# Early load of the second batch into a spare buffer, and a rebalanced schedule for the first batch

A Trainium2 kernel in raw Bass, reviewed for correctness before it was run.

## The reference

~~~python
import numpy as np
import jax
import jax.numpy as jnp
def _softmax(x, axis=-1):
    return jax.nn.softmax(x, axis=axis)
def _gelu(x):
    return jax.nn.gelu(x, approximate=True)
def _silu(x):
    return jax.nn.silu(x)
def _sigmoid(x):
    return jax.nn.sigmoid(x)
def _layernorm(x, axis=-1, eps=1e-05):
    m = jnp.mean(x, axis=axis, keepdims=True)
    v = jnp.var(x, axis=axis, keepdims=True)
    return (x - m) / jnp.sqrt(v + eps)
def _scatter_add(tgt, idx, src, axis=0):
    return tgt.at[idx].add(src)
def _segment_sum(src, seg, n):
    return jax.ops.segment_sum(src, seg, n)
kernel_name = 'mk_recurrent_d1_jaxref_r4_177763'
def setup_inputs(seed: int=0):
    np.random.seed(seed)
    _w = jnp.asarray
    def _L0_attn_setup():
        import jax, jax.numpy as jnp
        import numpy as np
        D_INNER = 512
        D_STATE = 16
        DT_RANK = 128
        BATCH = 2
        SEQLEN = 512
        key = jax.random.key(seed)
        ks = jax.random.split(key, 5)
        x = jax.random.normal(ks[0], (BATCH, SEQLEN, D_INNER), dtype=jnp.float32)
        x_proj_w = jax.random.normal(ks[1], (DT_RANK + 2 * D_STATE, D_INNER), dtype=jnp.float32) * (1.0 / np.sqrt(D_INNER))
        dt_proj_w = jax.random.normal(ks[2], (D_INNER, DT_RANK), dtype=jnp.float32) * (1.0 / np.sqrt(DT_RANK))
        dt_proj_b = jax.random.normal(ks[3], (D_INNER,), dtype=jnp.float32) * 0.1
        a_init = jnp.broadcast_to(jnp.arange(1, D_STATE + 1, dtype=jnp.float32)[None, :], (D_INNER, D_STATE))
        A_log = jnp.log(a_init)
        D_param = jnp.ones((D_INNER,), dtype=jnp.float32)
        return {'x': x, 'x_proj_w': x_proj_w, 'dt_proj_w': dt_proj_w, 'dt_proj_b': dt_proj_b, 'A_log': A_log, 'D_param': D_param}
    _L0_attn_in = _L0_attn_setup()
    def _L0_ffn_setup():
        import jax, jax.numpy as jnp
        import numpy as np
        N, S, D = (8, 512, 512)
        O = 512
        E = 8
        K = 2
        key = jax.random.key(seed)
        ks = jax.random.split(key, 5)
        scale_in = 1.0 / np.sqrt(D)
        x = jax.random.normal(ks[0], (N, S, D), dtype=jnp.float32)
        gate_w = jax.random.uniform(ks[1], (D, E), dtype=jnp.float32, minval=-scale_in, maxval=scale_in)
        gate_b = jax.random.uniform(ks[2], (E,), dtype=jnp.float32, minval=-scale_in, maxval=scale_in)
        expert_w = jax.random.uniform(ks[3], (E, D, O), dtype=jnp.float32, minval=-scale_in, maxval=scale_in)
        expert_b = jax.random.uniform(ks[4], (E, O), dtype=jnp.float32, minval=-scale_in, maxval=scale_in)
        return {'x': x, 'gate_w': gate_w, 'gate_b': gate_b, 'expert_w': expert_w, 'expert_b': expert_b}
    _L0_ffn_in = _L0_ffn_setup()
    _d = {'L0_attn_x': _L0_attn_in['x'], 'L0_attn_x_proj_w': _L0_attn_in['x_proj_w'], 'L0_attn_dt_proj_w': _L0_attn_in['dt_proj_w'], 'L0_attn_dt_proj_b': _L0_attn_in['dt_proj_b'], 'L0_attn_A_log': _L0_attn_in['A_log'], 'L0_attn_D_param': _L0_attn_in['D_param'], 'L0_ffn_gate_w': _L0_ffn_in['gate_w'], 'L0_ffn_gate_b': _L0_ffn_in['gate_b'], 'L0_ffn_expert_w': _L0_ffn_in['expert_w'], 'L0_ffn_expert_b': _L0_ffn_in['expert_b']}
    _x0 = _d['L0_attn_x']
    _d['L0_attn_x'] = jax.random.normal(jax.random.fold_in(jax.random.key(seed), 1), (16, 512, 512), dtype=_x0.dtype)
    del _x0
    return _d
def reference(L0_attn_x, L0_attn_x_proj_w, L0_attn_dt_proj_w, L0_attn_dt_proj_b, L0_attn_A_log, L0_attn_D_param, L0_ffn_gate_w, L0_ffn_gate_b, L0_ffn_expert_w, L0_ffn_expert_b):
    def _L0_attn_ref(x, x_proj_w, dt_proj_w, dt_proj_b, A_log, D_param):
        import jax, jax.numpy as jnp
        import numpy as np
        D_INNER = 512
        D_STATE = 16
        DT_RANK = 128
        BATCH = 2
        SEQLEN = 512
        dt_rank = dt_proj_w.shape[1]
        d_state = A_log.shape[1]
        x_dbl = jnp.einsum('bld,kd->blk', x, x_proj_w)
        delta_un = x_dbl[..., :dt_rank]
        Bm = x_dbl[..., dt_rank:dt_rank + d_state]
        Cm = x_dbl[..., dt_rank + d_state:]
        delta = jax.nn.softplus(jnp.einsum('blr,dr->bld', delta_un, dt_proj_w) + dt_proj_b)
        A = -jnp.exp(A_log)
        delta_a_exp = jnp.exp(jnp.einsum('bld,dn->bldn', delta, A))
        delta_b_x = jnp.einsum('bld,bln,bld->bldn', delta, Bm, x)
        dae_t = jnp.moveaxis(delta_a_exp, 1, 0)
        dbx_t = jnp.moveaxis(delta_b_x, 1, 0)
        C_t = jnp.moveaxis(Cm, 1, 0)
        def step(state, inp):
            dae, dbx, c = inp
            state = dae * state + dbx
            y = jnp.einsum('bdn,bn->bd', state, c)
            return (state, y)
        init = jnp.zeros((x.shape[0], x.shape[2], d_state), dtype=x.dtype)
        _, ys = jax.lax.scan(step, init, (dae_t, dbx_t, C_t))
        y = jnp.moveaxis(ys, 0, 1)
        return y + x * D_param
    def _L0_ffn_ref(x, gate_w, gate_b, expert_w, expert_b):
        import jax, jax.numpy as jnp
        import numpy as np
        N, S, D = (8, 512, 512)
        O = 512
        E = 8
        K = 2
        gate_logits = jnp.einsum('nsd,de->nse', x, gate_w) + gate_b
        _, top_idx = jax.lax.top_k(gate_logits, K)
        all_out = jax.nn.relu(jnp.einsum('nsd,edo->nseo', x, expert_w) + expert_b)
        sel = jnp.take_along_axis(all_out, top_idx[..., None], axis=2)
        return sel.mean(axis=2)
    x = L0_attn_x
    xn = _layernorm(x, axis=-1)
    s = _L0_attn_ref(xn, L0_attn_x_proj_w, L0_attn_dt_proj_w, L0_attn_dt_proj_b, L0_attn_A_log, L0_attn_D_param)
    g = _silu(_L0_ffn_ref(xn, L0_ffn_gate_w, L0_ffn_gate_b, L0_ffn_expert_w, L0_ffn_expert_b))
    x = x + s * g
    return x
_drawn_inputs = setup_inputs
def setup_inputs(seed=0):
    import zlib
    import numpy as np
    out = dict(_drawn_inputs(seed))
    spreads = {'L0_attn_D_param': (1.0, 0.2)}
    factors = {}
    for name, (base, spread) in spreads.items():
        noise = np.random.default_rng([zlib.crc32(name.encode()), seed]).standard_normal(out[name].shape)
        drawn = base * np.exp(spread * noise) if base else spread * noise
        out[name] = jnp.asarray(drawn.astype(out[name].dtype))
    for name, factor in factors.items():
        out[name] = (out[name] * factor).astype(out[name].dtype)
    return out
~~~

## The kernel before

This version passed the check below.

Parts that the change does not touch are left out, as marked.

~~~python
from contextlib import ExitStack
import concourse.bass as bass
from concourse import mybir
ALU = mybir.AluOpType
ACT = mybir.ActivationFunctionType
AXIS = mybir.AxisListType
F32 = mybir.dt.float32
F32R = mybir.dt.float32r
U32 = mybir.dt.uint32
P = 128
LN_EPS = 1e-5
DA_BANKS = 3
AGAIN = 59
D_SLOTS = 4
DBX_PAIRS = 4
QUAD = 4
STEPS = {0: "Z1", 9: "Z2", 16: "NT0", 18: "NT1", 20: "NT2", 23: "NT3", 25: "NX0", 27: "NX1", 30: "Z3",
         37: "NK", 41: "NR", 43: "NS", 46: "NZ0"}
FIRST_STEPS = {0: "Z1", 9: "Z2", 21: "NT0", 23: "NT1", 25: "NT2", 27: "NT3", 29: "NX0", 31: "NX1", 33: "Z3",
               40: "NK", 45: "NR", 46: "NS", 50: "NZ0"}
LEAD_STEPS = ["NT0", "NT1", "NT2", "NT3", "NX0", "NX1", "NR", "NS", "NZ0", "NK"]
ORDER = list(STEPS.values())
COPY_AT = {6: "Z1", 15: "Z2", 22: "NT0", 24: "NT1", 25: "NT2", 28: "NT3", 31: "NX0", 34: "NX1", 37: "Z3",
           46: "NR", 48: "NS", 51: "NZ0"}
FIRST_COPY_AT = {6: "Z1", 15: "Z2", 27: "NT0", 29: "NT1", 31: "NT2", 33: "NT3", 35: "NX0", 37: "NX1", 39: "Z3",
                 51: "NR", 52: "NS", 56: "NZ0"}
DELTA_AT = {10: "Z1", 19: "Z2", 41: "Z3", 55: "NZ0"}
FIRST_DELTA_AT = {10: "Z1", 19: "Z2", 43: "Z3", 60: "NZ0"}
FRONT = {"sum": (2, 3, 4, 4), "mean": 5, "square": (5, 7, 10, 11), "root": 12, "step": (13, 14, 15),
         "apply": (16, 17, 18, 18), "gate": 34, "rank": 40}
FIRST_FRONT = {"sum": (9, 10, 11, 12), "mean": 13, "square": (13, 14, 15, 16), "root": 16, "step": (17, 18, 19),
               "apply": (19, 19, 20, 20), "gate": 37, "rank": 44}
XD_AT = {62: 0, 14: 1, 32: 2, 47: 3}
XD_ADD_AT = 1
POOL_C = (2, 2, 1, 0)
TILES = 15
TILE_AT = {j: i for i, j in enumerate((8, 11, 15, 18, 22, 26, 29, 33, 36, 40, 44, 47, 51, 54, 58))}
FIRST_TILE_AT = {14 + (i * 34) // 10: i for i in range(TILES)}
LAST_TILE_AT = {5 + (i * 34) // 10: i for i in range(TILES)}
TURN_LEAD = 4
EVAC_LAG = 1
RELU_LAG = 6
BUSY_UNITS = range(16, 35)
LOAD_LAG = EVAC_LAG
STORE_LAG = 1
ROWS_AT = (61, 63)
SEND_AT = (11, 11)
COPY_Y_AT = {26: 0, 41: 1, 57: 2, 8: 3}
SIG_AT = ((28, 29, 30), (43, 44, 45), (58, 59, 60), (9, 11, 12))
LAST_SIG_AT = ((27, 28, 29), (43, 44, 45), (47, 48, 49), (51, 53, 54))
FIRST_AT = {3: (0, 1), 4: (2,), 6: (3,)}
SECOND_AT = {5: (0,), 6: (1,), 8: (2, 3)}
SCATTER_AT = {11: (0, 1, 2), 12: (3, 4, 5), 13: (6, 7)}
FIRST_SCATTER_AT = {12: (0, 1, 2), 13: (3, 4, 5), 14: (6, 7)}
def build(nc, x, xw, dw, db, alog, dpar, gw, gb, ew, eb, out):
    B, T, D = x.shape
    R = dw.shape[0]
    N = alog.shape[2]
    E = gw.shape[1]
    DT, TT = D // P, T // P
    UNITS = DT * N
    NQ = N // QUAD
    QUADS = DT * NQ
    NPAIR = N // 2
    PROJ = R + 2 * N + E
    BLK = 2 * TT
    WRING = 3
    CONST = 5 + TILES + E
    CONST_P = CONST + E + 4
    ND = [QUAD - POOL_C[q % NQ] for q in range(QUADS)]
    DVE_C = sum(ND)
    POOL_QUADS = [q for q in range(QUADS) if POOL_C[q % NQ]]
    PQ = len(POOL_QUADS) // DT
    ctx = ExitStack()
    with ctx:
        def sb(name, shape, dt=F32):
            return ctx.enter_context(nc.sbuf_tensor(name, shape, dt))
        def psum(name, shape):
            return ctx.enter_context(nc.psum_tensor(name, shape, F32))
        def sem(name):
            return ctx.enter_context(nc.semaphore(name))
        bc_dram = nc.dram_tensor("bc_rows", (B, 2 * N * T), F32, kind="Internal").ap()
        xs_dram = [nc.dram_tensor(f"xs_rows{i}", (TILES * P, D), F32, kind="Internal").ap() for i in range(2)]
        ys_dram = [nc.dram_tensor(f"ys_rows{i}", (TILES * P, D), F32, kind="Internal").ap() for i in range(2)]
# ... lines 85 to 91 left out
        ones = sb("ones", [P, E])
        seg = sb("seg", [P, E * BLK])
        thr = sb("thr", [P, E])
        iota = sb("iota", [P, TILES])
# ... lines 96 to 104 left out
        w_sb = sb("w_sb", [P, WRING, DT, D])
        xn = sb("xn", [P, TT, D])
        stats = sb("stats", [P, TT, 6])
        mv = sb("mv", [P, TT, 2])
        eps = sb("eps", [P, 1])
        rstd = sb("rstd", [P, TT])
        newt = sb("newt", [P, TT])
        x_sum = sb("x_sum", [P, TT])
        x_neg = sb("x_neg", [P, TT])
        x_sq = sb("x_sq", [P, TT])
# ... lines 115 to 125 left out
        xD = sb("xD", [P, T])
        tok = sb("tok", [P, TT, PROJ])
        dbx = sb("dbx", [P, DBX_PAIRS, 2, T])
        p_sb = sb("p_sb", [P, D_SLOTS, T])
# ... lines 130 to 133 left out
        topf = sb("topf", [P, TT, 2])
        hot = sb("hot", [P, E + 1, BLK])
        place = sb("place", [P, E, BLK])
        tiles_own = sb("tiles_own", [P, E])
# ... lines 138 to 149 left out
        w_const = sem("w_const")
        x_in = sem("x_in")
        w_in = [sem(f"w_in{r}") for r in range(WRING)]
        b_in = [sem(f"b_in{q}") for q in range(NQ)]
# ... lines 154 to 160 left out
        zero_st = [sem("zero_st0"), sem("zero_st1")]
        sorted_st = sem("sorted_st")
        acc_in = [sem(f"acc_in{tt}") for tt in range(TT)]
        const_p = sem("const_p")
# ... lines 165 to 209 left out
        def from_start(count):
            return max(count, 0) if isinstance(count, int) else count
        def is_last(b):
            return isinstance(b, int) and b == B - 1
        def is_first(b):
            return isinstance(b, int) and b == 0
        def is_second(b):
            return isinstance(b, int) and b == 1
        def step_no(b, name):
            if b is None:
                return LEAD_STEPS.index(name)
            order = [s for s in ORDER if s[0] != "N"] if is_last(b) else ORDER
            return b * len(ORDER) + (len(LEAD_STEPS) + order.index(name))
        def next_step(b, name):
            return step_no(None, name) if is_first(b) else step_no(b - 1, name)
        def steps_at(b):
            return FIRST_STEPS if is_first(b) else STEPS
        def front_at(b):
            return FIRST_FRONT if is_first(b) else FRONT
        def tiles_at(b):
            return FIRST_TILE_AT if is_first(b) else LAST_TILE_AT if is_last(b) else TILE_AT
        def relus_at(b):
            return {j + RELU_LAG + (j in BUSY_UNITS): i for j, i in tiles_at(b).items()}
        def relus_before(b):
            return {} if is_first(b) else relus_at(b - 1)
        def copies_at(b):
            return FIRST_COPY_AT if is_first(b) else COPY_AT
        def deltas_at(b):
            return FIRST_DELTA_AT if is_first(b) else DELTA_AT
        def sig_at(b):
            return LAST_SIG_AT if is_last(b) else SIG_AT
        def delta_step(b, dt):
            return next_step(b, "NZ0") if dt == 0 else step_no(b, f"Z{dt}")
        def bank_of(j):
            return (j if j <= AGAIN else j - 1) % DA_BANKS
        def back(j):
            return next(i for i in range(1, UNITS) if bank_of((j - i) % UNITS) == bank_of(j))
        def on_dve(j):
            return j % QUAD < ND[j // QUAD]
        def dve_no(b, j):
            return b * DVE_C + (sum(ND[:j // QUAD]) + j % QUAD)
        def quad_no(b, q):
            return b * len(POOL_QUADS) + POOL_QUADS.index(q)
# ... lines 253 to 262 left out
            return b * (UNITS // 2) + k
        def tile_no(b, i):
            return b * TILES + i
        def in_ring(pair, par, i):
            return pair * TILES + (par * TILES + i) // 2
        block = ctx.enter_context(nc.Block())
        def over_batches(body):
            for b in range(B):
                body(b, b % 2, b // 2)
        @block.sync
        def _(sp):
            def load_x(b):
                if b > 0:
                    sp.wait_ge(proj_done, next_step(b - 1, "NT3") + 1)
                    sp.wait_ge(sorted_st, b * BLK * 16)
                sp.dma_start(xn[:], x[b].rearrange("(t p) d -> p t d", p=P)).then_inc(x_in, 16)
            def zero_rows(i):
                for t in range(0, TILES, TT):
                    n = min(TT, TILES - t)
                    sp.dma_start(xs_dram[i][t * P:(t + n) * P, :].rearrange("(t p) d -> p t d", p=P),
                                 acc[:, 0:n, :]).then_inc(zero_st[i], 16)
            def send_bc(b):
                sp.wait_ge(proj_used, next_step(b, "NS") + 1)
                sp.dma_start(bc_dram[bass.ds(b, 1), :].rearrange("a (r t) -> (a r) t", t=T),
                             bc_row[:]).then_inc(bc_out, 16)
            def load_bc(b, dst, row, n, done):
                src = bc_dram[bass.ds(b, 1), row * T:(row + n) * T].rearrange("a f -> (a f)").partition_broadcast(P)
                sp.dma_start(dst.rearrange("p n t -> p (n t)"), src).then_inc(done, 16)
            def load_b(b, q):
                load_bc(b, b_sb[:, q * QUAD:(q + 1) * QUAD, :], q * QUAD, QUAD, b_in[q])
# ... lines 293 to 296 left out
            def next_b(b, q):
                sp.wait_ge(dbx_ready, pair_no(b, 2 * (QUADS - NQ + q) + 1) + 1)
                load_b(b + 1, q)
            def next_c(b, q):
                sp.wait_ge(p_ready, dve_no(b, UNITS - N + q * QUAD + ND[q] - 1) + 1)
                load_c(b + 1, q)
            def next_cp(b, q):
                sp.wait_ge(pp_ready, quad_no(b, QUADS - NQ + q) + 1)
                load_cp(b + 1, q)
            def load_w(b, i):
                g = tile_no(b, i)
                sp.wait_ge(tiles_ready, b + 1)
                sp.wait_ge(z_done, from_start(g - WRING + 1))
                e = sp.value_load(expert_u[0:1, b % 2, i:i + 1], min_val=0, max_val=E - 1)
                sp.dma_start(w_sb[:, i % WRING], ew[bass.ds(e, 1)].rearrange("a (c k) o -> k (a c) o", k=P)
                             ).then_inc(w_in[i % WRING], 16)
            def load_xo(b, tt):
                sp.wait_ge(out_sum, from_start(b * TT + tt - 1))
                sp.dma_start(xo[:, tt % 2], x[b, tt * P:(tt + 1) * P, :]).then_inc(xo_in[tt % 2], 16)
            def store_out(b, tt):
                sp.wait_ge(out_sum, b * TT + tt + 1)
                sp.dma_start(out[b, tt * P:(tt + 1) * P, :], acc[:, tt]).then_inc(out_st[tt], 16)
            def load_first_rows(i):
                sp.wait_ge(sorted_st, BLK * 16)
                sp.dma_start(xs[:, i], xs_dram[0][i * P:(i + 1) * P, :]).then_inc(xs_in[i], 16)
            load_x(0)
            for dst, src in ((xwg_sb[:, :, 0:R + 2 * N], xw.rearrange("(c k) r -> k c r", k=P)), (dw_sb[:], dw),
                             (db_sb[:], db), (a_sb[:], alog), (dpar_sb[:], dpar),
                             (xwg_sb[:, :, R + 2 * N:], gw.rearrange("(c k) e -> k c e", k=P)),
                             (gb_sb[:], gb.rearrange("a e -> (a e)").partition_broadcast(P)),
                             (s_sb[0:E, 0, 0, :], eb), (s_sb[32:32 + E, 0, 0, :], eb)):
                sp.dma_start(dst, src).then_inc(w_const, 16)
            sp.wait_ge(acc_zero, 1)
            zero_rows(0)
            send_bc(0)
            sp.wait_ge(bc_out, 16)
            load_b(0, 0)
            for q in range(NQ):
                if q + 1 < NQ:
                    load_b(0, q + 1)
                load_c(0, q)
                if POOL_C[q]:
                    load_cp(0, q)
            load_w(0, 0)
            load_first_rows(0)
            load_first_rows(1)
            load_x(1)
            load_w(0, 1)
            zero_rows(1)
            for b in range(B):
                nxt = b < B - 1
                for i in range(TILES):
                    if b > 0 and i == 3:
                        load_xo(b - 1, 0)
                        if b > 1:
                            store_out(b - 2, 3)
                    if b > 0 and i == 6:
                        load_xo(b - 1, 1)
                    if i + 2 < TILES:
                        load_w(b, i + 2)
                    if b > 0:
                        if i == 0:
                            if b > 1:
                                load_xo(b - 2, 3)
                                store_out(b - 2, 2)
                        if i == 7:
                            store_out(b - 1, 0)
                        if i == 9:
                            load_xo(b - 1, 2)
                        if i == 11:
                            store_out(b - 1, 1)
                            if not nxt:
                                load_xo(b - 1, 3)
                    if nxt:
                        if i == SEND_AT[b > 0]:
                            send_bc(b + 1)
                        if i == 11:
                            sp.wait_ge(bc_out, (b + 2) * 16)
                            next_b(b, 0)
                        if i == 12:
                            next_b(b, 1)
                            next_c(b, 0)
                        if i == 13:
                            next_c(b, 1)
                            if b < B - 2:
                                load_x(b + 2)
                            next_b(b, 2)
                        if i == 14:
                            next_c(b, 2)
                            next_b(b, 3)
                            next_cp(b, 0)
                            load_w(b + 1, 0)
                            next_c(b, 3)
                            next_cp(b, 1)
                            load_w(b + 1, 1)
                            next_cp(b, 2)
                    elif i == 13:
                        store_out(b - 1, 2)
                        load_xo(b, 0)
            store_out(B - 2, 3)
            load_xo(B - 1, 1)
            for tt in range(TT):
                if tt + 2 < TT:
                    load_xo(B - 1, tt + 2)
                store_out(B - 1, tt)
            for tt in range(TT):
                sp.wait_ge(out_st[tt], B * 16)
        @block.gpsimd
        def _(pool):
# ... lines 406 to 415 left out
            for e in range(E):
                nc.gpsimd.memset(seg[:, e * BLK:e * BLK + 1], 0.0).then_inc(const_p, 1)
            nc.gpsimd.affine_select(out=ident[:], in_=ident[:], compare_op=ALU.not_equal, fill=1.0,
                                    base=0, pattern=[[-1, P]], channel_multiplier=1).then_inc(const_p, 1)
# ... lines 420 to 436 left out
            def times_c_quad(b, q):
# ... lines 438 to 443 left out
                nc.gpsimd.tensor_tensor(pp_sb[:, slot, 0:c], h_sb[:, slot, 0:c], c_sb[:, n:n + c, :],
                                        ALU.mult).then_inc(pp_ready, 1)
            def scatter(b, par, blks):
                if 0 in blks:
                    pool.wait_ge(rows_ready, b + 1)
# ... lines 449 to 451 left out
                for blk in blks:
                    nc.gpsimd.indirect_dma_start(
                        xs_dram[par], bass.IndirectOffsetOnAxis(ap=row_u[:, par, blk:blk + 1], axis=0),
                        xn[:, blk % TT, :], None).then_inc(sorted_st, 16)
            def gather_first(b, par, pair, tts):
                if 0 in tts:
                    pool.wait_ge(ys_out[0], in_ring(pair, par, TILES + 1) * 16)
                    pool.wait_ge(ys_out[1], in_ring(pair, par, TILES) * 16)
                if is_first(b):
                    pool.wait_ge(zero_st[1], 4 * 16)
                for tt in tts:
# ... lines 463 to 468 left out
                for tt in tts:
                    pool.wait_ge(acc_in[tt], b * 32 + 16)
                for tt in tts:
                    nc.gpsimd.indirect_dma_start(
                        acc[:, tt, :], None, ys_dram[par],
                        bass.IndirectOffsetOnAxis(ap=row_u[:, par, TT + tt:TT + tt + 1], axis=0),
                        compute_op=ALU.add).then_inc(acc_in[tt], 16)
            def batch(b, par, pair):
                before = pair if par else pair - 1
                for j in range(QUADS):
                    dbx_pair(b, 2 * j)
                    dbx_pair(b, 2 * j + 1)
                    if is_first(b) and j == 1:
                        scatter(0, 0, range(BLK))
                    if j - 2 in POOL_QUADS:
                        times_c_quad(b, j - 2)
                    elif j - 2 + QUADS in POOL_QUADS and not is_first(b):
                        times_c_quad(b - 1, j - 2 + QUADS)
                    if not is_first(b):
                        if j in FIRST_AT:
                            gather_first(b - 1, 1 - par, before, FIRST_AT[j])
                        if j in SECOND_AT:
                            gather_second(b - 1, 1 - par, SECOND_AT[j])
                    at = FIRST_SCATTER_AT if is_first(b) else SCATTER_AT
                    if not is_last(b) and j in at:
                        scatter(b + 1, 1 - par, at[j])
                    if is_last(b) and j == QUADS - 1:
                        gather_first(b, par, pair, range(TT))
            over_batches(batch)
            for q in (QUADS - 2, QUADS - 1):
                if q in POOL_QUADS:
                    times_c_quad(B - 1, q)
            gather_second(B - 1, 1, range(TT))
        @block.scalar
        def _(act):
            LN_PARTS = ("sum", "mean", "square0", "square1", "square2", "square3", "var", "log", "root", "root2", "error", "factor", "rstd", "shift")
            def ln_no(b, part):
                return 2 + (b - 1) * len(LN_PARTS) + LN_PARTS.index(part) + 1
            def ln_sum(b, tt):
                act.wait_ge(x_in, (b + 1) * 16)
                done = nc.scalar.activation(xn[:, tt, :], xn[:, tt, :], ACT.Copy, accum_out=x_sum[:, tt:tt + 1])
                if tt == TT - 1:
                    done.then_inc(ln_act, 1)
            def ln_mean(b):
                act.wait_ge(ln_act, ln_no(b, "sum"))
                nc.scalar.activation(x_neg[:], x_sum[:], ACT.Copy, scale=-1.0 / D).then_inc(ln_act, 1)
            def ln_square(b, tt):
                act.wait_ge(ln_act, ln_no(b, "square0") + tt - 1)
                act.wait_ge(hot_ready, b)
                nc.scalar.activation(tok[:].rearrange("p t r -> p (t r)")[:, 0:D], xn[:, tt, :], ACT.Square,
                                            bias=x_neg[:, tt:tt + 1], accum_out=x_sq[:, tt:tt + 1]).then_inc(ln_act, 1)
            def ln_rsqrt(b):
                act.wait_ge(ln_act, ln_no(b, "square3"))
                nc.scalar.activation(x_var[:], x_sq[:], ACT.Identity, scale=1.0 / D, bias=eps[:, 0:1]).then_inc(ln_act, 1)
                act.wait_ge(ln_act, ln_no(b, "var"))
                nc.scalar.activation(rstd[:], x_var[:], ACT.Ln).then_inc(ln_act, 1)
                act.wait_ge(ln_act, ln_no(b, "log"))
                nc.scalar.activation(rstd[:], rstd[:], ACT.Exp, scale=-0.5).then_inc(ln_act, 1)
            def ln_step(b, part):
                if part == 0:
                    act.wait_ge(ln_act, ln_no(b, "root"))
                    nc.scalar.activation(newt[:], rstd[:], ACT.Square).then_inc(ln_act, 1)
                    act.wait_ge(ln_act, ln_no(b, "root2"))
                    for tt in range(TT):
                        last = nc.scalar.activation(newt[:, tt:tt + 1], newt[:, tt:tt + 1], ACT.Copy,
                                                    scale=x_var[:, tt:tt + 1])
                    last.then_inc(ln_act, 1)
                if part == 1:
                    act.wait_ge(ln_act, ln_no(b, "error"))
                    nc.scalar.activation(newt[:], newt[:], ACT.Identity, scale=-0.5,
                                         bias=three_half[:, 0:1]).then_inc(ln_act, 1)
                    act.wait_ge(ln_act, ln_no(b, "factor"))
                    for tt in range(TT):
                        last = nc.scalar.activation(rstd[:, tt:tt + 1], rstd[:, tt:tt + 1], ACT.Copy,
                                                    scale=newt[:, tt:tt + 1])
                    last.then_inc(ln_act, 1)
                if part == 2:
                    act.wait_ge(ln_act, ln_no(b, "rstd"))
                    for tt in range(TT):
                        last = nc.scalar.activation(shift[:, tt:tt + 1], x_neg[:, tt:tt + 1], ACT.Copy,
                                                    scale=rstd[:, tt:tt + 1])
                    last.then_inc(ln_act, 1)
            def ln_root(b):
                act.wait_ge(bn_done, b * 6 + 2)
                nc.scalar.activation(rstd[:], mv[:, :, 1], ACT.Ln, bias=eps[:, 0:1]).then_inc(ln_act, 1)
                act.wait_ge(ln_act, b * 2 + 1)
                nc.scalar.activation(rstd[:], rstd[:], ACT.Exp, scale=-0.5).then_inc(ln_act, 1)
            def ln_apply(b, tt):
                if is_first(b):
                    act.wait_ge(bn_done, 6)
                else:
                    act.wait_ge(ln_act, ln_no(b, "shift"))
                nc.scalar.activation(xn[:, tt, :], xn[:, tt, :], ACT.Identity, scale=rstd[:, tt:tt + 1],
                                     bias=shift[:, tt:tt + 1]).then_inc(xn_ready, 1)
            def copy_t(b, par, dt, no):
                act.wait_ge(proj_done, no + 1)
                if dt == 0:
                    act.wait_ge(u_ready, from_start((b - 1) * DT))
                    act.wait_ge(xd_ready, from_start((b - 1) * DT))
                nc.scalar.activation(xT[:, par, dt, :], proj_ps[:], ACT.Copy).then_inc(proj_used, 1)
            def copy_tok(b, pair, no):
                act.wait_ge(proj_done, no + 1)
                act.wait_ge(hot_ready, b)
                nc.scalar.activation(tok[:, 2 * pair:2 * pair + 2, :],
                                     proj_ps[:, 0:2 * PROJ].rearrange("p (t r) -> p t r", r=PROJ),
                                     ACT.Copy).then_inc(proj_used, 1)
            def copy_dun(no):
                act.wait_ge(proj_done, no + 1)
                nc.scalar.activation(dun[:], proj_ps[:], ACT.Copy).then_inc(proj_used, 1)
            def copy_bc(b, no):
                act.wait_ge(proj_done, no + 1)
                act.wait_ge(bc_out, b * 16)
                nc.scalar.activation(bc_row[:], proj_ps[0:2 * N, :], ACT.Copy).then_inc(proj_used, 1)
            def softplus(b, dt, no, part):
                k = b * DT + dt
# ... lines 584 to 590 left out
                if part == 1:
                    act.wait_ge(sp_step, k * 2 + 1)
                    nc.scalar.activation(exp_part, exp_part, ACT.Exp, scale=-1.0).then_inc(sp_step, 1)
                if part == 2:
                    act.wait_ge(sp_step, k * 2 + 2)
                    nc.scalar.activation(exp_part, exp_part, ACT.Ln, bias=1.0).then_inc(sp_ready, 1)
            def keep_delta(b, dt):
                act.wait_ge(u_ready, b * DT + dt + 1)
                nc.scalar.activation(delta[:, dt % 2, :], proj_ps[:], ACT.Copy).then_inc(proj_used, 1)
            def times_d(b, par, dt):
                act.wait_ge(proj_used, next_step(b, f"NT{dt}") + 1)
                act.wait_ge(xd_used, b * DT + dt)
                nc.scalar.activation(xD[:], xT[:, par, dt, :], ACT.Copy,
                                     scale=dpar_sb[:, dt:dt + 1]).then_inc(xd_ready, 1)
            def da_unit(b, j):
                dt, n = j // N, j % N
# ... lines 607 to 609 left out
                r = back(j)
                before, of = (j - r, b) if j >= r else (j - r + UNITS, b - 1)
                if on_dve(before):
                    act.wait_ge(p_ready, from_start(dve_no(of, before) + 1))
                else:
                    act.wait_ge(scanned, from_start(u - r + 1))
                nc.scalar.activation(scan_ps[:, bank_of(j), :], delta[:, dt % 2, :], ACT.Exp,
                                     scale=a_sb[:, dt, n:n + 1]).then_inc(da_ready, 1)
            def copy_y(b, par, dt):
                k = b * DT + dt
                act.wait_ge(p_used, dve_no(b, dt * N + N - QUAD + ND[dt * NQ + NQ - 1] - 1) + 1)
                act.wait_ge(pp_used, (k + 1) * PQ)
                act.wait_ge(out_sum, from_start((b - 1) * TT))
                nc.scalar.activation(s_sb[:, par, :, dt * P:(dt + 1) * P], y_ps[:, dt % 2],
                                     ACT.Copy).then_inc(y_used, 1)
            def keep_turned(b, par, i):
                g = tile_no(b, i)
                act.wait_ge(xt_done, g + 1)
                act.wait_ge(z_done, from_start(g - 1))
                nc.scalar.activation(xsT[:, (par * TILES + i) % 2], xt_ps[:], ACT.Copy).then_inc(xst_ready, 1)
            def tile_relu(b, par, pair, i):
                slot = (par * TILES + i) % 2
                act.wait_ge(z_done, tile_no(b, i) + 1)
                act.wait_ge(ys_out[slot], in_ring(pair, par, i) * 16)
                nc.scalar.activation(r_sb[:, slot], z_ps[:], ACT.Relu, scale=0.5).then_inc(r_ready, 1)
            def load_rows(b, par, i):
                slot = (par * TILES + i) % 2
                act.wait_ge(xt_done, from_start(tile_no(b, i) - 1))
                if i < 2:
                    act.wait_ge(sorted_st, (b + 1) * BLK * 16)
                nc.scalar.dma_start(xs[:, slot], xs_dram[par][i * P:(i + 1) * P, :]).then_inc(xs_in[slot], 16)
            def store_rows(b, par, i):
# ... lines 642 to 647 left out
            def sigmoid(b, tt, part):
                c = b * TT * 2 + tt * 2
                z = z_buf(b, tt)
                if part == 0:
                    act.wait_ge(y_used, b * DT + DT if is_last(b) else b * DT + DT + 1 + (tt if z_in_y(b, tt) else 0))
                    act.wait_ge(acc_in[tt], (b + 1) * 32)
                    if not is_last(b) or tt == 0:
                        act.wait_ge(out_sum, from_start(b * TT + tt))
                    nc.scalar.activation(z, acc[:, tt], ACT.Exp, scale=-1.0).then_inc(sig_step, 1)
                if part == 1:
                    act.wait_ge(sig_step, c + 1)
                    nc.scalar.activation(z, z, ACT.Ln, bias=1.0).then_inc(sig_step, 1)
                if part == 2:
                    act.wait_ge(sig_step, c + 2)
                    nc.scalar.activation(z, z, ACT.Exp, scale=-1.0).then_inc(sig_ready, 1)
            act.add_instruction(mybir.InstLoadActFuncSet(
                name=nc.get_next_instruction_name(), act_func_set_id=6,
# ... lines 665 to 681 left out
            act.wait_ge(a_ready, 1)
            def batch(b, par, pair):
                nxt = not is_last(b)
                front, sig = front_at(b), sig_at(b)
# ... lines 686 to 764 left out
        def _(dve):
            def ln_stats(b, tt):
                dve.wait_ge(x_in, (b + 1) * 16)
                nc.vector.bn_stats(stats[:, tt, :], xn[:, tt, :]).then_inc(bn_done if tt == TT - 1 else bn_part, 1)
            def ln_var(b):
                dve.wait_ge(bn_part, (b + 1) * (TT - 1))
# ... lines 771 to 806 left out
            GATE_CHAIN = 3
            def gate(b):
                dve.wait_ge(proj_used, next_step(b, "NX1") + 1)
                c = b * GATE_CHAIN
                nc.vector.memset(pad[:], 0.0)
# ... lines 812 to 827 left out
            RANK_CHAIN = 9
            def rank(b, par):
                no = next_step(b, "NK")
                c = b * RANK_CHAIN
# ... lines 832 to 904 left out
            def combine(b, par, tt):
# ... lines 906 to 911 left out
                dve.wait_ge(out_step, c + 1)
                nc.vector.tensor_tensor(z, z, s_sb[:, par, tt], ALU.mult).then_inc(out_step, 1)
                dve.wait_ge(out_step, c + 2)
                dve.wait_ge(xo_in[tt % 2], (b * 2 + tt // 2 + 1) * 16)
# ... lines 916 to 931 left out
            for lo in (0, 32):
                nc.vector.tensor_copy(eb_sb[lo:lo + E, :], s_sb[lo:lo + E, 0, 0, :]).then_inc(eb_step, 1)
            dve.wait_ge(eb_step, 5)
            nc.vector.tensor_scalar(pidx[:], pidx[:], -1.0, None, ALU.add).then_inc(eb_step, 1)
# ... lines 936 to 940 left out
            rank(0, 0)
            def batch(b, par, pair):
                nxt = not is_last(b)
                copies, front, sig = copies_at(b), front_at(b), sig_at(b)
# ... lines 945 to 972 left out
        def _(pe):
# ... lines 974 to 1000 left out
            def count_rows(b, no):
# ... lines 1002 to 1004 left out
                nc.tensor.matmul(proj_ps[:, 0:E * BLK], tri[:], flat, start=True, stop=True)
                nc.tensor.matmul(proj_ps[:, E * BLK:2 * E * BLK], ones[:, 0:1].to_broadcast([P, P]), flat,
                                 start=True, stop=True).then_inc(proj_done, 1)
            def dt_proj(dt, no):
                bank_free(no)
                nc.tensor.matmul(proj_ps[:], dw_sb[:, dt * P:(dt + 1) * P], dun[:],
                                 start=True, stop=True).then_inc(proj_done, 1)
            def turn_rows(b, par, pair, i):
                g = tile_no(b, i)
                slot = (par * TILES + i) % 2
                pe.wait_ge(xs_in[slot], (in_ring(pair, par, i) + 1) * 16)
                pe.wait_ge(xst_ready, g)
                for c in range(DT):
# ... lines 1018 to 1020 left out
            def tile(b, par, i):
# ... lines 1022 to 1025 left out
                if i == 0:
                    pe.wait_ge(ehot_ready, b + 1)
                    if is_first(b):
                        pe.wait_ge(eb_step, 7)
                pe.wait_ge(r_ready, g)
# ... lines 1031 to 1066 left out
            def steps_for(name, b, par, no):
                if name[:2] == "NT":
                    turn_x(b, int(name[2]), no)
                elif name[:2] == "NX":
                    x_proj_gate(par, int(name[2]), no)
                elif name == "NR":
                    turn_tok(0, R, no)
                elif name == "NS":
                    turn_tok(R, R + 2 * N, no)
                elif name == "NK":
                    count_rows(b, no)
                elif name == "NZ0":
                    dt_proj(0, no)
            pe.wait_ge(const_p, CONST_P)
            for name in LEAD_STEPS:
                if name == "NX0":
                    pe.wait_ge(w_const, 9 * 16)
                steps_for(name, 0, 0, step_no(None, name))
            def batch(b, par, pair):
                steps, tiles = steps_at(b), tiles_at(b)
                for j in range(UNITS):
                    name = steps.get(j)
                    if name and name[0] == "N":
                        if not is_last(b):
                            steps_for(name, b + 1, 1 - par, step_no(b, name))
                    elif name:
                        dt_proj(int(name[1]), step_no(b, name))
                    if j + TURN_LEAD in tiles:
                        turn_rows(b, par, pair, tiles[j + TURN_LEAD])
                    if j in tiles:
                        tile(b, par, tiles[j])
                    if on_dve(j):
                        add_y(b, j)
                    if j % QUAD == 2:
                        q = j // QUAD - 2
                        if q in POOL_QUADS:
                            add_y_quad(b, q)
                        elif q + QUADS in POOL_QUADS and not is_first(b):
                            add_y_quad(b - 1, q + QUADS)
            over_batches(batch)
            for q in (QUADS - 2, QUADS - 1):
                if q in POOL_QUADS:
                    add_y_quad(B - 1, q)
_SHAPES = {"out": (16, 512, 512)}
def kernel(L0_attn_x, L0_attn_x_proj_w, L0_attn_dt_proj_w, L0_attn_dt_proj_b, L0_attn_A_log, L0_attn_D_param,
# ... lines 1112 to 1134 left out
    args = [nc.dram_tensor(f"in_{n}", a.shape, mb.dt.from_np(a.dtype), kind="ExternalInput").ap()
            for n, a in arrays.items()]
    out = nc.dram_tensor("out", _SHAPES["out"], mb.dt.float32, kind="ExternalOutput").ap()
    build(nc, *args, out)
    r = run_bass_kernel_spmd(nc, [{f"in_{n}": a for n, a in arrays.items()}], core_ids=[0])
    return r.results[0]["out"]
~~~

## The change

The first batch used a later schedule than the others, because the second batch's rows could not be loaded into `xn` until the first batch's transposes and scatters had finished with it. The change loads those rows early into the unused half `s_sb[:, 1]`, normalises from there into `xn`, and brings the first batch's front work onto nearly the steady schedule. It also splits the first scatter over two Pool steps, zeroes the second row buffer earlier, issues one transpose group two units ahead, and moves a few copies, relus and residual loads to even out the engines.

~~~diff
--- before.py
+++ after.py
@@ -15,44 +15,45 @@
 DBX_PAIRS = 4
 QUAD = 4
 STEPS = {0: "Z1", 9: "Z2", 16: "NT0", 18: "NT1", 20: "NT2", 23: "NT3", 25: "NX0", 27: "NX1", 30: "Z3",
          37: "NK", 41: "NR", 43: "NS", 46: "NZ0"}
-FIRST_STEPS = {0: "Z1", 9: "Z2", 21: "NT0", 23: "NT1", 25: "NT2", 27: "NT3", 29: "NX0", 31: "NX1", 33: "Z3",
-               40: "NK", 45: "NR", 46: "NS", 50: "NZ0"}
+FIRST_STEPS = {0: "Z1", 9: "Z2", 16: "NT0", 18: "NT1", 21: "NT2", 24: "NT3", 25: "NX0", 27: "NX1", 30: "Z3",
+               37: "NK", 41: "NR", 43: "NS", 46: "NZ0"}
 LEAD_STEPS = ["NT0", "NT1", "NT2", "NT3", "NX0", "NX1", "NR", "NS", "NZ0", "NK"]
 ORDER = list(STEPS.values())
-COPY_AT = {6: "Z1", 15: "Z2", 22: "NT0", 24: "NT1", 25: "NT2", 28: "NT3", 31: "NX0", 34: "NX1", 37: "Z3",
+COPY_AT = {6: "Z1", 15: "Z2", 22: "NT0", 24: "NT1", 26: "NT2", 28: "NT3", 31: "NX0", 34: "NX1", 37: "Z3",
            46: "NR", 48: "NS", 51: "NZ0"}
-FIRST_COPY_AT = {6: "Z1", 15: "Z2", 27: "NT0", 29: "NT1", 31: "NT2", 33: "NT3", 35: "NX0", 37: "NX1", 39: "Z3",
-                 51: "NR", 52: "NS", 56: "NZ0"}
+FIRST_COPY_AT = {6: "Z1", 15: "Z2", 22: "NT0", 24: "NT1", 27: "NT2", 29: "NT3", 31: "NX0", 34: "NX1", 37: "Z3",
+                 46: "NR", 48: "NS", 51: "NZ0"}
 DELTA_AT = {10: "Z1", 19: "Z2", 41: "Z3", 55: "NZ0"}
-FIRST_DELTA_AT = {10: "Z1", 19: "Z2", 43: "Z3", 60: "NZ0"}
+FIRST_DELTA_AT = DELTA_AT
 FRONT = {"sum": (2, 3, 4, 4), "mean": 5, "square": (5, 7, 10, 11), "root": 12, "step": (13, 14, 15),
          "apply": (16, 17, 18, 18), "gate": 34, "rank": 40}
-FIRST_FRONT = {"sum": (9, 10, 11, 12), "mean": 13, "square": (13, 14, 15, 16), "root": 16, "step": (17, 18, 19),
-               "apply": (19, 19, 20, 20), "gate": 37, "rank": 44}
+FIRST_FRONT = FRONT
 XD_AT = {62: 0, 14: 1, 32: 2, 47: 3}
 XD_ADD_AT = 1
 POOL_C = (2, 2, 1, 0)
 TILES = 15
 TILE_AT = {j: i for i, j in enumerate((8, 11, 15, 18, 22, 26, 29, 33, 36, 40, 44, 47, 51, 54, 58))}
-FIRST_TILE_AT = {14 + (i * 34) // 10: i for i in range(TILES)}
+FIRST_TILE_AT = {17 + (i * 32) // 10: i for i in range(TILES)}
 LAST_TILE_AT = {5 + (i * 34) // 10: i for i in range(TILES)}
 TURN_LEAD = 4
+TURN_AHEAD = {29: 2}
 EVAC_LAG = 1
 RELU_LAG = 6
-BUSY_UNITS = range(16, 35)
+BUSY_UNITS = range(16, 33)
 LOAD_LAG = EVAC_LAG
 STORE_LAG = 1
 ROWS_AT = (61, 63)
 SEND_AT = (11, 11)
-COPY_Y_AT = {26: 0, 41: 1, 57: 2, 8: 3}
+COPY_Y_AT = {27: 0, 41: 1, 57: 2, 8: 3}
 SIG_AT = ((28, 29, 30), (43, 44, 45), (58, 59, 60), (9, 11, 12))
 LAST_SIG_AT = ((27, 28, 29), (43, 44, 45), (47, 48, 49), (51, 53, 54))
 FIRST_AT = {3: (0, 1), 4: (2,), 6: (3,)}
 SECOND_AT = {5: (0,), 6: (1,), 8: (2, 3)}
 SCATTER_AT = {11: (0, 1, 2), 12: (3, 4, 5), 13: (6, 7)}
 FIRST_SCATTER_AT = {12: (0, 1, 2), 13: (3, 4, 5), 14: (6, 7)}
+LEAD_SCATTER_AT = {1: (0, 1, 2, 3), 2: (4, 5, 6, 7)}
 def build(nc, x, xw, dw, db, alog, dpar, gw, gb, ew, eb, out):
     B, T, D = x.shape
     R = dw.shape[0]
     N = alog.shape[2]
@@ -227,8 +228,12 @@
         def front_at(b):
             return FIRST_FRONT if is_first(b) else FRONT
         def tiles_at(b):
             return FIRST_TILE_AT if is_first(b) else LAST_TILE_AT if is_last(b) else TILE_AT
+        def turns_at(b):
+            return {j - TURN_LEAD - TURN_AHEAD.get(j, 0): i for j, i in tiles_at(b).items()}
+        def x_rows(b):
+            return s_sb[:, 1] if is_second(b) else xn[:]
         def relus_at(b):
             return {j + RELU_LAG + (j in BUSY_UNITS): i for j, i in tiles_at(b).items()}
         def relus_before(b):
             return {} if is_first(b) else relus_at(b - 1)
@@ -271,12 +276,12 @@
                 body(b, b % 2, b // 2)
         @block.sync
         def _(sp):
             def load_x(b):
-                if b > 0:
+                if b > 1:
                     sp.wait_ge(proj_done, next_step(b - 1, "NT3") + 1)
                     sp.wait_ge(sorted_st, b * BLK * 16)
-                sp.dma_start(xn[:], x[b].rearrange("(t p) d -> p t d", p=P)).then_inc(x_in, 16)
+                sp.dma_start(x_rows(b), x[b].rearrange("(t p) d -> p t d", p=P)).then_inc(x_in, 16)
             def zero_rows(i):
                 for t in range(0, TILES, TT):
                     n = min(TT, TILES - t)
                     sp.dma_start(xs_dram[i][t * P:(t + n) * P, :].rearrange("(t p) d -> p t d", p=P),
@@ -327,8 +332,10 @@
                              (s_sb[0:E, 0, 0, :], eb), (s_sb[32:32 + E, 0, 0, :], eb)):
                 sp.dma_start(dst, src).then_inc(w_const, 16)
             sp.wait_ge(acc_zero, 1)
             zero_rows(0)
+            load_x(1)
+            zero_rows(1)
             send_bc(0)
             sp.wait_ge(bc_out, 16)
             load_b(0, 0)
             for q in range(NQ):
@@ -339,11 +346,9 @@
                     load_cp(0, q)
             load_w(0, 0)
             load_first_rows(0)
             load_first_rows(1)
-            load_x(1)
             load_w(0, 1)
-            zero_rows(1)
             for b in range(B):
                 nxt = b < B - 1
                 for i in range(TILES):
                     if b > 0 and i == 3:
@@ -356,9 +361,8 @@
                         load_w(b, i + 2)
                     if b > 0:
                         if i == 0:
                             if b > 1:
-                                load_xo(b - 2, 3)
                                 store_out(b - 2, 2)
                         if i == 7:
                             store_out(b - 1, 0)
                         if i == 9:
@@ -387,8 +391,10 @@
                             next_cp(b, 0)
                             load_w(b + 1, 0)
                             next_c(b, 3)
                             next_cp(b, 1)
+                            if b > 0:
+                                load_xo(b - 1, 3)
                             load_w(b + 1, 1)
                             next_cp(b, 2)
                     elif i == 13:
                         store_out(b - 1, 2)
@@ -477,10 +483,10 @@
                 before = pair if par else pair - 1
                 for j in range(QUADS):
                     dbx_pair(b, 2 * j)
                     dbx_pair(b, 2 * j + 1)
-                    if is_first(b) and j == 1:
-                        scatter(0, 0, range(BLK))
+                    if is_first(b) and j in LEAD_SCATTER_AT:
+                        scatter(0, 0, LEAD_SCATTER_AT[j])
                     if j - 2 in POOL_QUADS:
                         times_c_quad(b, j - 2)
                     elif j - 2 + QUADS in POOL_QUADS and not is_first(b):
                         times_c_quad(b - 1, j - 2 + QUADS)
@@ -505,18 +511,18 @@
             def ln_no(b, part):
                 return 2 + (b - 1) * len(LN_PARTS) + LN_PARTS.index(part) + 1
             def ln_sum(b, tt):
                 act.wait_ge(x_in, (b + 1) * 16)
-                done = nc.scalar.activation(xn[:, tt, :], xn[:, tt, :], ACT.Copy, accum_out=x_sum[:, tt:tt + 1])
+                done = nc.scalar.activation(x_rows(b)[:, tt, :], x_rows(b)[:, tt, :], ACT.Copy, accum_out=x_sum[:, tt:tt + 1])
                 if tt == TT - 1:
                     done.then_inc(ln_act, 1)
             def ln_mean(b):
                 act.wait_ge(ln_act, ln_no(b, "sum"))
                 nc.scalar.activation(x_neg[:], x_sum[:], ACT.Copy, scale=-1.0 / D).then_inc(ln_act, 1)
             def ln_square(b, tt):
                 act.wait_ge(ln_act, ln_no(b, "square0") + tt - 1)
                 act.wait_ge(hot_ready, b)
-                nc.scalar.activation(tok[:].rearrange("p t r -> p (t r)")[:, 0:D], xn[:, tt, :], ACT.Square,
+                nc.scalar.activation(tok[:].rearrange("p t r -> p (t r)")[:, 0:D], x_rows(b)[:, tt, :], ACT.Square,
                                             bias=x_neg[:, tt:tt + 1], accum_out=x_sq[:, tt:tt + 1]).then_inc(ln_act, 1)
             def ln_rsqrt(b):
                 act.wait_ge(ln_act, ln_no(b, "square3"))
                 nc.scalar.activation(x_var[:], x_sq[:], ACT.Identity, scale=1.0 / D, bias=eps[:, 0:1]).then_inc(ln_act, 1)
@@ -557,9 +563,11 @@
                 if is_first(b):
                     act.wait_ge(bn_done, 6)
                 else:
                     act.wait_ge(ln_act, ln_no(b, "shift"))
-                nc.scalar.activation(xn[:, tt, :], xn[:, tt, :], ACT.Identity, scale=rstd[:, tt:tt + 1],
+                if is_second(b):
+                    act.wait_ge(sorted_st, BLK * 16)
+                nc.scalar.activation(xn[:, tt, :], x_rows(b)[:, tt, :], ACT.Identity, scale=rstd[:, tt:tt + 1],
                                      bias=shift[:, tt:tt + 1]).then_inc(xn_ready, 1)
             def copy_t(b, par, dt, no):
                 act.wait_ge(proj_done, no + 1)
                 if dt == 0:
@@ -1082,18 +1090,18 @@
                 if name == "NX0":
                     pe.wait_ge(w_const, 9 * 16)
                 steps_for(name, 0, 0, step_no(None, name))
             def batch(b, par, pair):
-                steps, tiles = steps_at(b), tiles_at(b)
+                steps, tiles, turns = steps_at(b), tiles_at(b), turns_at(b)
                 for j in range(UNITS):
                     name = steps.get(j)
                     if name and name[0] == "N":
                         if not is_last(b):
                             steps_for(name, b + 1, 1 - par, step_no(b, name))
                     elif name:
                         dt_proj(int(name[1]), step_no(b, name))
-                    if j + TURN_LEAD in tiles:
-                        turn_rows(b, par, pair, tiles[j + TURN_LEAD])
+                    if j in turns:
+                        turn_rows(b, par, pair, turns[j])
                     if j in tiles:
                         tile(b, par, tiles[j])
                     if on_dve(j):
                         add_y(b, j)
~~~

## The check

The check is the build for the chip, then a run in the instruction-level simulator with its race detector on. The run must end, and the outputs must be finite and agree with the reference within bounds. The ways it can end:

A. it passes
B. a data race: two accesses to the same memory (SBUF, PSUM or DRAM) that nothing orders, a PSUM bank conflict among them
C. a semaphore race: a wait that different increments can meet, or an increment or clear that is not ordered with a wait and can change what the wait sees
D. deadlock or hang: instructions wait on each other for ever, whether the build finds the cycle, the simulator stops, or the run times out
E. NaN or inf turns up in an output or on the way
F. wrong values: finite, but they differ from the reference by more than the check allows
G. a read of memory that was never written or still holds another tile's data, or an access out of bounds
H. the build refuses the kernel: no space, an operand or instruction that the hardware rules do not allow, or a check of the builder such as low-precision accumulation
I. the chip stops the program with an error

## The review, before the run

**The new buffer, `s_sb[:, 1]`.** `load_x(1)` writes it. `ln_sum`, `ln_square` and `ln_apply` for batch 1 use it on ScalarE after `x_in >= 32`.
- The `eb` staging uses only `s_sb[..., 0, 0, :]`.
- `copy_y(0)` writes half 0. The first `copy_y` into half 1 is at unit 27 of batch 1, after `ln_apply(1)`.
- The slice is `[P, TT, D]` fp32, the same as `xn`.

**`xn` rewritten by `ln_apply(1)`.** The old load's `proj_done` and `sorted_st` waits are gone for b = 1. In their place stands `act.wait_ge(sorted_st, BLK * 16)`, which is 128.
- All eight scatter DMAs of batch 0 must finish to reach 128.
- They follow `rows_ready`, and so `rank(0)`, and so PE's NK step, which comes after NT0..NT3. PE's reads of `xn` are therefore covered too.
- `scatter(1)` needs rows derived from the new `xn`, so it cannot supply any of those 128 counts.
- `load_x(2)` keeps both waits.

**`x_in`, the least trusted place.** The DVE waits for 16 in `ln_stats(0, tt)`.
- `load_x(1)` now adds its 16 after only `sp.wait_ge(acc_zero, 1)`. Previously PE progress ordered it behind the statistics.
- The Trainium skill's DMA page says that two in-flight DMAs sharing a semaphore can fill each other's count, and that issue order on one queue does not order completion.
- It is safe if the `acc_zero` increment follows the DVE's `x_in` wait. That producer is not shown. If the memset is on Pool, or ahead of the statistics on the DVE, this is a semaphore race.

**`tok` scratch at unit 5 instead of 13.** `hot_ready >= 1` covers the gate's read. ScalarE's own NR and NS copies have already waited for PE's reads. Safe.

**Zero rows.** `zero_rows(1)` still follows `acc_zero`. `gather_first(0)` waits for `zero_st[1]` at 64 before overwriting `acc`. The two buffers have separate semaphores. Safe.

**Scatter split.** Groups (0–3) and (4–7) total 8 × 16. The shown `rows_ready` wait is in the group with block 0, and Pool runs in order. At Pool step 2, `dbx_pair` 5 needs only units 2–3 scanned, so ScalarE's unit-16 wait on the scatter closes no cycle.

**Deadlock, FIRST schedule.** Tiles are at 17, 20, 23, 26, 29, 33…; turns at 13, 16, 19, 22, 23, 29….
- The evacuation call is hidden. The old steady turn at 25 sits behind NX0, which waits for the NT3 copy at unit 28. The evacuation must therefore come later than that, which fits tile + 1.
- Tile 1 (PE 20) waits for relu 0 at ACT 24. By then ACT needs only turn 2 (PE 19) and NT1 (PE 18).
- Turn 4 (PE 23) waits for the evacuation of tile 3 at ACT 27. That needs turn 3 (PE 22) and tile 1 (PE 20).
- NX0 (PE 25) waits for the copy at ACT 29 of NT3 (PE 24). `da_unit(29)` needs p(26), whose slot was freed by `add_y` of unit 20.
- Z3 (PE 30) waits for ACT 34. NK (PE 37) waits for ACT 41, as in the steady schedule.

**Steady schedule.** Turn 6 moves to PE 23 and waits for ACT 27, which needs turn 5 (PE 22). NT3 (PE 23) waits for ACT 26. `copy_y` at 27 still precedes the sigmoid at 28. The keys of `turns_at` and `relus_at` stay distinct and in order for all three tile maps.

**Residual loads.** `load_xo(b - 1, 3)` at the end of trip b replaces `load_xo(b - 2, 3)` at the start of trip b + 1. The set of loads is unchanged, including the last batches. Its wait, `out_sum >= (b-1)*TT + 2`, is met by the combine of row block 1 earlier in batch b.

**Numerics and space.** The arithmetic is unchanged and nothing is allocated.

Everything visible closes except `x_in` behind `acc_zero`. The detailed retuning around it suggests the path has been exercised.

A 0.50, B 0.06, C 0.29, D 0.08, E 0.01, F 0.02, G 0.02, H 0.01, I 0.01

Forecast: A

## The result

The version failed with a semaphore race.

~~~text
SemaphoreRace: SP (I-67) increments semaphore 101:x_in from 16 to 32 and is not ordered after DVE (I-14817)'s wait for it >= 16, which can be met by SP (I-52) (incremented it to 16) and also by this update: on hardware the wait may pass after either.
~~~

## The repair

A later version passed the same check. Against the failing version:

~~~diff
--- before.py
+++ after.py
@@ -271,18 +271,20 @@
         def in_ring(pair, par, i):
             return pair * TILES + (par * TILES + i) // 2
         block = ctx.enter_context(nc.Block())
         def over_batches(body):
             for b in range(B):
                 body(b, b % 2, b // 2)
         @block.sync
         def _(sp):
             def load_x(b):
+                if b == 1:
+                    sp.wait_ge(bn_done, 1)
                 if b > 1:
                     sp.wait_ge(proj_done, next_step(b - 1, "NT3") + 1)
                     sp.wait_ge(sorted_st, b * BLK * 16)
                 sp.dma_start(x_rows(b), x[b].rearrange("(t p) d -> p t d", p=P)).then_inc(x_in, 16)
             def zero_rows(i):
                 for t in range(0, TILES, TT):
                     n = min(TT, TILES - t)
                     sp.dma_start(xs_dram[i][t * P:(t + n) * P, :].rearrange("(t p) d -> p t d", p=P),
                                  acc[:, 0:n, :]).then_inc(zero_st[i], 16)
~~~

## Why

The two increments come from one line, run for two batches: `sp.dma_start(x_rows(b), ...).then_inc(x_in, 16)`. `load_x(0)` takes `x_in` from 0 to 16 and `load_x(1)` takes it from 16 to 32.

The numbers in the message fit a count of the SP stream. If I-52 is `load_x(0)`, the nine `w_const` loads are I-53 to I-61 and `sp.wait_ge(acc_zero, 1)` is I-62. The four DMAs of `zero_rows(0)` (t = 0, 4, 8, 12) are I-63 to I-66, and `load_x(1)` is I-67. This takes each DMA and each wait as one number.

The wait is `dve.wait_ge(x_in, (b + 1) * 16)` in `ln_stats`, with b = 0, hence 16. It means that the rows of batch 0 have landed in `xn`. By the time DVE evaluates it, SP may already have issued `load_x(1)`. Increments of the second load can then help `x_in` reach 16, so the wait no longer says which load finished. That is the tool's complaint.

Before the change, `load_x(1)` passed `if b > 0:` and waited for `proj_done >= next_step(0, "NT3") + 1`. That is PE's lead NT3 step. It transposes the normalised `xn`, so it comes after `ln_apply(0)`, after `bn_done` at 6, and after every batch-0 `ln_stats` wait. The later position, behind `send_bc(0)` and its wait on `proj_used`, gave the same order again.

The change removed both. `if b > 1:` exempts batch 1 from the guard, and the call moves up to stand right after `zero_rows(0)`. Only `acc_zero` stands between the two loads. The verdict shows that nothing orders its increment after the DVE wait.

The new destination `s_sb[:, 1]` removed the data conflict on `xn`. The wait `act.wait_ge(sorted_st, BLK * 16)` in `ln_apply` protects the later rewrite of `xn`. Neither orders the increment of `x_in`. The loads write different memory and share only the semaphore.

The repair adds `if b == 1:` with `sp.wait_ge(bn_done, 1)`. In `ln_stats`, the instruction for tt = TT - 1 increments `bn_done` and the others increment `bn_part`. So `bn_done` at 1 means that the last batch-0 `bn_stats` has finished. DVE runs in order, so if the batch-0 calls go through tt in ascending order (they are not printed), all four of its waits for 16 have passed before SP issues `load_x(1)`.

This is a cure and not only silence, because the second increment cannot now start before the first wait is over. It closes no cycle: the only wait in `ln_stats` is for `load_x(0)`, which SP issued earlier, and the repaired version ran to its end.

The repair changes nothing else, and the repaired version passed the check. The tile map, `TURN_AHEAD`, the split scatter, the earlier `zero_rows(1)` and the moved `load_xo` therefore have nothing to do with this failure.

Putting the old guard back at the new position would probably not do (not run). Its `sorted_st` part waits for Pool's scatters, which come after `dbx_pair` calls of batch 0, while SP issues `load_b(0, 0)` only later.

Not settled: which engine increments `acc_zero`, which of the four `ln_stats` waits is I-14817, and what the added wait costs in time.

## On a chip

It could do harm: the Trainium skill's page "DMA: Bandwidth & Descriptors" says that a DMA's 16 counts come from engines that finish independently, and that two DMAs in flight on one semaphore have let a wait pass before the first had landed. Here `bn_stats` could then read parts of `xn` that `load_x(0)` has not yet filled, giving wrong statistics for batch 0. How likely that is, with nine weight loads and four zeroing stores issued in between, no run shows.

## The review in hindsight

The review named the cause and chose another letter. It called `x_in` the least trusted place, described the shared count and wrote: "If the memset is on Pool, or ahead of the statistics on the DVE, this is a semaphore race." It then gave C 0.29 and forecast A.

The step that went wrong is the last one: "The detailed retuning around it suggests the path has been exercised." Careful tuning says nothing about order, and it was allowed to settle a question that the review had left open.

The producer of `acc_zero` is left out, so certainty was not available. The printed lines still leaned one way. The only printed use of `acc_zero` comes before `zero_rows(0)`, which copies `acc` to DRAM, and zeroing `acc` has no need of `x`. The diff also shows that `if b > 0:` became `if b > 1:`, and that the replacement wait sits on ScalarE in `ln_apply`, where it comes after `load_x(1)` and cannot hold that load's increment back. No printed line ordered `load_x(1)` after the `ln_stats` wait, which should have put C first.

Nothing in the check contradicted the rest: the version that passed differs only by the new wait on `bn_done`.

## What to carry to other kernels

A guard in front of a DMA may protect both the destination buffer and the meaning of the semaphore count. When a load is sent to a spare buffer and its guard dropped, check the semaphore separately: every wait for the earlier count must have passed, or the issuing engine must be ordered after that count, by its own wait or through an engine that waited for it, before the next increment is issued. If no line gives that order, wait on something that each earlier waiter produces afterwards, as `bn_done` does here for the DVE, and check that the new wait closes no cycle. The Trainium skill's advice, one semaphore per in-flight slot, is another way to consider (not run here).
